# A change to a kernel

A Trainium2 kernel in raw Bass. Each change is traced through the code before it is run; then its result is given, and at the end why.

## The inputs

From the reference program:

~~~python
kernel_name = 'mk_gps_d1_gnn_r8_e12f5e'
~~~

The reference program's inputs, by name, type and shape:

~~~text
x: float32 [1250, 512]
src: int32 [41250]
dst: int32 [41250]
L0_gnn_W_self: float32 [512, 512]
L0_gnn_W_neigh: float32 [512, 512]
L0_gnn_b: float32 [512]
L0_mix_W_qkv: float32 [1536, 512]
L0_mix_b_qkv: float32 [1536]
L0_mix_W_out: float32 [512, 512]
L0_mix_b_out: float32 [512]
L0_ffn_router_w1: float32 [128, 512]
L0_ffn_router_b1: float32 [128]
L0_ffn_router_w2: float32 [8, 128]
L0_ffn_router_b2: float32 [8]
L0_ffn_norm_s_w: float32 [512]
L0_ffn_norm_s_b: float32 [512]
L0_ffn_norm_t_w: float32 [512]
L0_ffn_norm_t_b: float32 [512]
L0_ffn_sp_in_w: float32 [4, 1536, 512]
L0_ffn_sp_in_b: float32 [4, 1536]
L0_ffn_sp_out_w: float32 [4, 512, 512]
L0_ffn_sp_out_b: float32 [4, 512]
L0_ffn_tq_w: float32 [4, 512, 512]
L0_ffn_tq_b: float32 [4, 512]
L0_ffn_tk_w: float32 [4, 512, 512]
L0_ffn_tk_b: float32 [4, 512]
L0_ffn_tv_w: float32 [4, 512, 512]
L0_ffn_tv_b: float32 [4, 512]
L0_ffn_tp_w: float32 [4, 512, 512]
L0_ffn_tp_b: float32 [4, 512]
L0_ffn_cross_in_w: float32 [1536, 512]
L0_ffn_cross_in_b: float32 [1536]
L0_ffn_cross_out_w: float32 [512, 512]
L0_ffn_cross_out_b: float32 [512]
L0_ffn_norm_mlp_w: float32 [512]
L0_ffn_norm_mlp_b: float32 [512]
L0_ffn_mlp_w1: float32 [2048, 512]
L0_ffn_mlp_b1: float32 [2048]
L0_ffn_mlp_w2: float32 [512, 2048]
L0_ffn_mlp_b2: float32 [512]
~~~

## The kernel

This version passes the check below. Parts that the changes do not touch are left out, as marked.

~~~python
import numpy as np
from contextlib import ExitStack
import concourse.bass as bass
from concourse import mybir
F32 = mybir.dt.float32
F32R = mybir.dt.float32r
F16 = mybir.dt.float16
BF16 = mybir.dt.bfloat16
I32 = mybir.dt.int32
ACT = mybir.ActivationFunctionType
ALU = mybir.AluOpType
AX = mybir.AxisListType
NODES, D, HEADS, EXPERTS = 1250, 512, 8, 4
HD = D // HEADS
SCALE = HD ** -0.5
TOK = 125
NT = NODES // TOK
FB = D // 128
NP = 418
TP = 3 * NP
# ... lines 21 to 23 left out
NCH = EDGES // (ET * CH)
EPC = ET * CH
WIN = 32
NW = 40
# ... lines 28 to 31 left out
EPS = 1e-5
MLPQ = 4
BLK = FB * 128
V_GNN, V_MIX, V_MIXO = 0, 4, 16
V_SW, V_SB, V_TW, V_TB = 20, 24, 28, 32
V_CIN, V_COUT, V_MW, V_MB, V_M1, V_M2, V_R1 = 36, 48, 52, 56, 60, 76, 80
NVEC = 81
def slots_of(lengths):
    out = []
# ... lines 41 to 47 stand in the diff
        if SLOTS[k - d] == SLOTS[k]:
            return d
    return None
def since_in_loop(base, length, passes, r):
# ... lines 52 to 58 stand in the diff
AGG_OF, AGG_BANK = [0, 2, 3, 4], [0, 0, 3, 0]
RING = 4
OUT_BANK = 4
T_BANK, T_BANKS = 5, 3
AHEAD = 3
def score_plan(causal):
    plan, at = [], 1
    for n in range(2 * NT):
# ... lines 67 to 80 left out
        at = (at + count) % RING
# ... lines 82 to 84 left out
    for bank, first, n in pieces:
# ... lines 86 to 90 left out
def build(nc, A, out):
    ctx = ExitStack()
    with ctx:
        def sem(name):
            return ctx.enter_context(nc.semaphore(name))
        place = {"end": -(-nc.sbuf_base // 64) * 64}
        def sb(name, shape, dt, pos=None):
            pos = place["end"] if pos is None else pos
            size = 2 if dt in (F16, BF16) else 4
            for s in shape[1:]:
                size *= s
            place["end"] = pos + -(-size // 64) * 64
            assert place["end"] <= nc.sbuf_usable_end, name
            return nc.alloc_sbuf_tensor_at(name, shape, dt, offset=pos)
        ident = sb("ident", [128, 128], F32)
        identb = sb("identb", [128, 128], BF16)
        causal_mask = sb("causal_mask", [TOK, 3 * TOK], BF16)
        vecs = sb("vecs", [128, NVEC], F32)
# ... lines 109 to 112 left out
        w_raw = sb("w_raw", [128, 3, BLK], F32)
        w_hi = sb("w_hi", [128, 3, BLK], F32R)
        w_lo = sb("w_lo", [128, 3, BLK], F32R)
        xa_at = place["end"]
        xa_hi = sb("xa_hi", [128, FB, TP], F32R)
        xa_lo = sb("xa_lo", [128, FB, TP], F32R)
        xb_at = place["end"]
        xb_hi = sb("xb_hi", [128, FB, TP], F32R)
        xb_lo = sb("xb_lo", [128, FB, TP], F32R)
        feat_at = place["end"]
        feat = sb("feat", [128, FB, TP], F32)
        work_at = place["end"]
        tok_a = sb("tok_a", [TOK, NT, D], F32, work_at)
# ... lines 126 to 163 left out
        tok_b = sb("tok_b", [TOK, NT, D], F32, tok_b_at)
# ... lines 165 to 171 left out
        mean_col = sb("mean_col", [TOK, 1], F32)
        pooled = sb("pooled", [128, FB], F32)
        route = sb("route", [1, 64], F32)
# ... lines 175 to 181 stand in the diff
        q_stack = sb("q_stack", [128, 2, TP], F32R, work_at)
        k_hi = sb("k_hi", [128, 2, TP], F32R)
        k_lo = sb("k_lo", [128, 2, TP], F32R)
        v_feat = sb("v_feat", [128, TP], F32)
        v_tok = sb("v_tok", [TOK, NT, 2, 128], F32R)
        probs = sb("probs", [TOK, PROBS, NODES], F32)
        pt_hi = sb("pt_hi", [TOK, PT, 4 * TOK], F32R)
# ... lines 189 to 194 stand in the diff
        d_xt = nc.dram_tensor("d_xt", [2, 128, FB, TP], F32, kind="Internal").ap()
        s_const = sem("s_const")
        s_constv = sem("s_constv")
# ... lines 198 to 201 left out
        s_w_raw = [sem(f"s_w_raw{i}") for i in range(3)]
        s_w_split = sem("s_w_split")
        s_w_hi = sem("s_w_hi")
        s_w_used = sem("s_w_used")
        s_tr = sem("s_tr")
# ... lines 207 to 211 left out
        s_tmp = sem("s_tmp")
# ... lines 213 to 236 left out
        s_mixout = sem("s_mixout")
        s_x1 = sem("s_x1")
        s_st = sem("s_st")
# ... lines 240 to 246 stand in the diff
        s_route = sem("s_route")
        s_route_act = sem("s_route_act")
        s_ld_ev = sem("s_ld_ev")
# ... lines 250 to 268 left out
        s_o_half = sem("s_o_half")
        s_o = sem("s_o")
        s_xc_hi = sem("s_xc_hi")
# ... lines 272 to 295 stand in the diff
        NBATCH = [2 * sum(g + 1 if c else 5 for g in range(5)) for _, _, c in ATT]
        DELAY = [1, 0, 1]
        DELAY_DVE = [0, 0, 0]
# ... lines 299 to 351 left out
        def _(sp):
# ... lines 353 to 357 left out
            def weights(k, slot, ago, source):
                if ago is not None:
                    sp.wait_ge(s_w_split, k - ago + 1)
                sp.dma_start(w_raw[:, slot, :], source).then_inc(s_w_raw[slot], 16)
            def block_of(name, index):
                return A[name][bass.ds(index, 1), :, :].rearrange("o p n -> (o p) n")
# ... lines 364 to 386 left out
            for a, (name, base, _) in enumerate(ATT):
# ... lines 388 to 399 left out
                if a == 0:
                    sp.wait_ge(s_tr_act, 24)
                    sp.wait_ge(s_tmp, 24)
                    sp.dma_start(d_xt[0], f32(xb_hi[:, :, :])).then_inc(s_xt_st, 16)
                    sp.dma_start(d_xt[1], f32(xb_lo[:, :, :])).then_inc(s_xt_st, 16)
# ... lines 405 to 408 left out
                for j in range(4):
                    k = base + 12 + j
                    weights(k, SLOTS[k], since(k), block_of("w_" + name, first + 12 + j))
                if a == 0:
                    sp.wait_ge(s_w_used, base + 12)
# ... lines 414 to 432 stand in the diff
            pool.memset(ident[:, :], 0.0).then_inc(s_const, 1)
            pool.wait_ge(s_const, 1)
            pool.affine_select(out=ident[:, :], in_=ident[:, :], compare_op=ALU.not_equal, fill=1.0, base=0,
# ... lines 436 to 444 left out
            def carry_wait(column=20):
                return pool.tensor_tensor(pool_tick[:, column:column + 1], pool_tick[:, 21:22], pool_tick[:, 22:23], ALU.add)
            pool.memset(pool_tick[:, :], 0.0).then_inc(s_const, 1)
            pool.wait_ge(s_const, 9)
            def split(k, slot, ago, count):
                pool.wait_ge(s_w_raw[slot], 16 * count)
                if ago is not None:
                    pool.wait_ge(s_w_used, k - ago + 1)
                carry_wait()
# ... lines 454 to 459 stand in the diff
            def split_at(k):
                split(k, SLOTS[k], since(k), nth(k))
            def split_loop(base, length, i, r):
                per_pass = sum(x % 3 == r % 3 for x in range(length))
                split(base + length * i + r, r % 3, since_in_loop(base, length, 4, r), nth(base + r) + per_pass * i)
# ... lines 465 to 471 left out
            pool.wait_ge(s_x1, NT)
            pool.memset(mean_col[:, :], 1.0 / NODES).then_inc(s_const, 1)
            pool.iota(expert_no_i[:, :], [[0, 2], [1, EXPERTS]], base=-100, channel_multiplier=0).then_inc(s_const, 1)
            for a, (_, base, causal) in enumerate(ATT):
# ... lines 476 to 478 left out
                def prob(n, i):
                    pool.wait_ge(s_recip, 20 * (4 * a + i) + n + 1)
                    carry_wait(n)
                    p = probs[:, n % PROBS, 0:plan[n][0]]
                    pool.tensor_scalar(p, p, stats[:, n % PROBS, 7:8], 1.0, ALU.mult, ALU.mult).then_inc(s_prob, 1)
                with pool.Fori(0, 3) as i:
                    for n in range(10):
                        prob(n, i)
                    for r in range(3):
                        split_loop(base, 3, i + 1, r)
                    for n in range(10, 20):
                        prob(n, i)
# ... lines 491 to 503 stand in the diff
            flat = lambda ap: ap.rearrange("p (a n) -> p a n", a=3)
            act.wait_ge(s_constv, 2)
            def ln_root(n):
                act.wait_ge(s_ln, 8 * n + 3)
                act.activation(ln_r[:, 1, :], ln_r[:, 0, :], ACT.Sqrt).then_inc(s_ln_sqrt, 1)
            def banks_to_feature(base, targets):
                m = base
                for t0, nt in TB:
                    for f in range(FB):
                        act.wait_ge(s_tr, m + 1)
                        for x, (dst, sc, bi) in enumerate(targets):
                            o = dst[:, f, t0 * TOK:(t0 + nt) * TOK]
                            src = ps[:, 6 + m % 2, 0:nt * TOK]
                            if sc is None:
                                ins = act.activation(o, src, ACT.Copy)
                            else:
                                ins = act.activation(o, src, ACT.Identity, scale=vecs[:, sc + f:sc + f + 1],
                                                     bias=vecs[:, bi + f:bi + f + 1])
                        ins.then_inc(s_tr_act, 1)
                        m += 1
            ln_root(0)
            banks_to_feature(0, [(xa_hi, None, None)])
            act.activation(small[:, 6:7], small[:, 5:6], ACT.Copy).then_inc(s_win_free, 2)
# ... lines 527 to 542 left out
            with act.Fori(0, 4) as i:
                def mix_in(dst, bank, r, s):
                    act.wait_ge(s_w_used, W_MIX + 3 * i + (r + 1))
                    act.activation(flat(dst[:, :]), wide(bank), ACT.Identity,
                                   bias=vecs[:, bass.ds(V_MIX + 4 * r + i, 1)]).then_inc(s, 1)
# ... lines 548 to 568 left out
            for a, (name, base, causal) in enumerate(ATT):
# ... lines 570 to 574 left out
                with act.Fori(0, 4) as i:
                    P = 4 * a + i
                    act.wait_ge(s_w_used, base + 3 * i + 1)
                    for h in range(2):
                        lo = 64 * h
                        act.activation(flat(k_hi[lo:lo + 64, h, :]), ps[lo:lo + 64, 0:3, 0:NP], ACT.Identity,
                                       bias=bias[lo:lo + 64, bass.ds(b0 + i, 1)]).then_inc(s_k_hi, 1)
                    act.wait_ge(s_w_used, base + 3 * i + 2)
                    for h in range(2):
                        lo = 64 * h
                        act.activation(flat(q_stack[lo:lo + 64, h, :]), ps[lo:lo + 64, 3:6, 0:NP], ACT.Identity,
                                       bias=bias[lo:lo + 64, bass.ds(b0 + 4 + i, 1)]).then_inc(s_q_hi, 1)
# ... lines 587 to 594 left out
                    def half_out(g):
# ... lines 596 to 600 left out
                        act.activation(o_half[64 * h:64 * h + 64, :], ps[64 * (1 - h):64 * (1 - h) + 64, OUT_BANK, 0:2 * TOK],
                                       ACT.Copy).then_inc(s_o_half, 1)
                    act.wait_ge(s_w_used, base + 3 * i + 3)
                    v_bias = bias[:, bass.ds(b0 + 8 + i, 1)]
                    act.activation(v_feat[:, 2 * NP:TP], ps[:, 0, 0:NP], ACT.Identity, bias=v_bias)
                    act.activation(v_feat[:, 0:2 * NP].rearrange("p (a n) -> p a n", a=2), ps[:, 6:8, 0:NP],
                                   ACT.Identity, bias=v_bias).then_inc(s_v, 1)
# ... lines 608 to 618 left out
                    for what, m, g, b in order_behind(a, DELAY[a]):
                        if what == "s":
                            exps(m)
                        if what == "t":
                            act.wait_ge(s_pt, BASE_B[a] + nb * i + (m + 1))
                            if m >= PT:
                                act.wait_ge(s_pv, BASE_B[a] + nb * i + (m - PT + 1))
                            act.activation(pt_hi[:, m % PT, :], ps[0:TOK, T_BANK + m % T_BANKS, 0:4 * TOK], ACT.Copy)\
# ... lines 627 to 634 stand in the diff
                        act.wait_ge(s_xt_st, 32)
                        act.wait_ge(s_w_used, base + 12 + j + 1)
                        act.activation(flat(xb_hi[:, j, :]), wide(3 * (j % 2)), ACT.Identity,
                                       bias=sp_vecs[:, 12 + j:13 + j]).then_inc(s_pj_a, 1)
# ... lines 639 to 663 stand in the diff
            flat = lambda ap: ap.rearrange("p (a n) -> p a n", a=3)
            dve.memset(f32(xa_hi[:, :, NODES:TP]), 0.0)
            dve.memset(f32(xa_lo[:, :, NODES:TP]), 0.0)
            dve.memset(small[:, :], 0.0).then_inc(s_constv, 1)
            dve.wait_ge(s_const, 2)
            dve.tensor_copy(identb[:, :], ident[:, :]).then_inc(s_constv, 1)
            def norm(n, src, dst):
                for t in range(NT):
                    ins = dve.bn_stats(ln_stats[:, t, :], src[:, t, :])
                ins.then_inc(s_ln, 1)
                dve.wait_ge(s_ln, 8 * n + 1)
                for t in range(NT):
                    ins = dve.bn_aggr(ln_mv[:, t, :], ln_stats[:, t, :])
                ins.then_inc(s_ln, 1)
                dve.wait_ge(s_ln, 8 * n + 2)
                v, r, q, h = (ln_r[:, x, :] for x in range(4))
                dve.tensor_scalar(v, ln_mv[:, :, 1], EPS, None, ALU.add).then_inc(s_ln, 1)
                dve.wait_ge(s_ln_sqrt, n + 1)
                dve.reciprocal(q, r).then_inc(s_ln, 1)
                dve.wait_ge(s_ln, 8 * n + 4)
                dve.tensor_tensor(h, q, q, ALU.mult).then_inc(s_ln, 1)
                dve.wait_ge(s_ln, 8 * n + 5)
                dve.tensor_tensor(h, h, v, ALU.mult).then_inc(s_ln, 1)
                dve.wait_ge(s_ln, 8 * n + 6)
                dve.tensor_scalar(h, h, -0.5, 1.5, ALU.mult, ALU.add).then_inc(s_ln, 1)
                dve.wait_ge(s_ln, 8 * n + 7)
                dve.tensor_tensor(r, q, h, ALU.mult).then_inc(s_ln, 1)
                dve.wait_ge(s_ln, 8 * n + 8)
                for t in range(NT):
                    dve.tensor_scalar(dst[:, t, :], src[:, t, :], ln_mv[:, t, 0:1], ln_r[:, 1, t:t + 1],
                                      ALU.subtract, ALU.mult).then_inc(s_ln_done, 1)
            def banks_to_feature(base, targets):
                m = base
                for t0, nt in TB:
                    for f in range(FB):
                        dve.wait_ge(s_tr_act, m - GAP[base] + 1)
                        span = slice(t0 * TOK, (t0 + nt) * TOK)
                        src = ps[:, 6 + m % 2, 0:nt * TOK]
                        if targets[0][2] is None:
# ... lines 703 to 709 stand in the diff
                                ins = dve.tensor_scalar(norm_tmp[:, x, 0:nt * TOK], src, vecs[:, sc + f:sc + f + 1],
                                                        vecs[:, bi + f:bi + f + 1], ALU.mult, ALU.add)
                            ins.then_inc(s_tr_dve, 1)
                            dve.wait_ge(s_tr_dve, m - GAP[base] + 1)
                            for x, (hi, lo, sc, bi) in enumerate(targets):
                                ins = dve.tensor_tensor(lo[:, f, span], norm_tmp[:, x, 0:nt * TOK], f32(hi[:, f, span]),
                                                        ALU.subtract)
                                ins.then_inc(s_tmp, 1)
                        m += 1
# ... lines 719 to 865 left out
            for a, (name, base, causal) in enumerate(ATT):
# ... lines 867 to 871 left out
                with dve.Fori(0, 4) as i:
# ... lines 873 to 924 left out
                    for what, m, g, b in order_behind(a, DELAY_DVE[a]):
# ... lines 926 to 928 left out
                        if what == "t":
# ... lines 930 to 936 left out
                            dve.tensor_tensor(pt_lo[:, m % PT, :], ps[0:TOK, T_BANK + m % T_BANKS, 0:4 * TOK],
                                              f32(pt_hi[:, m % PT, :]), ALU.subtract).then_inc(s_pt_lo, 1)
                        if what == "o":
# ... lines 940 to 945 stand in the diff
                        .then_inc(s_xc_lo, 1)
                for j in range(FB):
                    bank = wide(3 * (j % 2))
                    if name == "sp":
                        dve.wait_ge(s_pj_a, j + 1)
                        dve.scalar_tensor_tensor(flat(xb_lo[:, j, :]), bank, sp_vecs[:, 12 + j:13 + j],
                                                 flat(f32(xb_hi[:, j, :])), ALU.add, ALU.subtract).then_inc(s_pj_d, 1)
                    if name == "tp":
                        dve.wait_ge(s_w_used, base + 12 + j + 1)
                        if j:
                            dve.wait_ge(s_pj_d, 4 + 3 * j)
                        dve.scalar_tensor_tensor(flat(proj_tmp[:, :]), bank, tp_vecs[:, 12 + j:13 + j],
                                                 flat(f32(xa_hi[:, j, :])), ALU.add, ALU.add).then_inc(s_pj_d, 1)
                        dve.wait_ge(s_pj_d, 4 + 3 * j + 1)
                        dve.tensor_tensor(proj_tmp[:, :], proj_tmp[:, :], f32(xa_lo[:, j, :]), ALU.add).then_inc(s_pj_d, 1)
# ... lines 961 to 992 stand in the diff
                pe.wait_ge(s_w_split, k + 1)
                parts = ((w_hi, x_hi), (w_hi, x_lo), (w_lo, x_hi))
                for c in range(FB):
                    for n, (w, x) in enumerate(parts):
                        for p in range(3):
                            ins = pe.matmul(ps[:, (bank + p) % 8, 0:NP], w[:, slot, 128 * c:128 * c + 128],
                                            x[:, c, NP * p:NP * p + NP], start=(first and c == 0 and n == 0),
                                            stop=(last and c == FB - 1 and n == 2))
                ins.then_inc(s_w_used, 1)
            def to_feature(base, norm_no, src):
                m = base
                for t0, nt in TB:
                    pe.wait_ge(s_ln_done, NT * norm_no + t0 + nt)
                    for f in range(FB):
                        if m - base >= 2:
                            pe.wait_ge(s_tr_dve, TRD[base] + (m - base) - 1)
                        for t in range(nt):
                            ins = pe.transpose(ps[:, 6 + m % 2, t * TOK:(t + 1) * TOK],
                                               src[:, t0 + t, 128 * f:128 * f + 128], ident[0:TOK, 0:TOK])
                        ins.then_inc(s_tr, 1)
                        m += 1
            def to_nodes(base, readers, read_base):
                for t in range(NT):
                    if t >= 2:
                        pe.wait_ge(readers, read_base + t - 1)
                    for f in range(FB):
                        ins = pe.transpose(ps[0:TOK, 6 + t % 2, 128 * f:128 * f + 128],
                                           feat[:, f, t * TOK:(t + 1) * TOK], ident[:, :])
                    ins.then_inc(s_tr, 1)
# ... lines 1022 to 1136 left out
            for a, (name, base, causal) in enumerate(ATT):
# ... lines 1138 to 1147 left out
                with pe.Fori(0, 4) as i:
# ... lines 1149 to 1188 left out
                    for what, m, g, b in order(a):
# ... lines 1190 to 1202 left out
                        if what == "p":
                            pe.wait_ge(s_pt_lo, BASE_B[a] + nb * i + (m + 1))
                            if b == 0 and g >= 1:
                                pe.wait_ge(s_o, 10 * P + g)
                            for x in range(2):
                                kt = 2 * b + x
                                for part in (pt_hi, pt_lo):
                                    ins = pe.matmul(ps[:, OUT_BANK, 0:2 * TOK], v_tok[:, kt, g // 5, :],
                                                    part[:, m % PT, 2 * TOK * x:2 * TOK * (x + 1)],
                                                    start=(kt == 0 and part is pt_hi),
# ... lines 1213 to 1247 stand in the diff
    g = {k: np.asarray(v) for k, v in inputs.items()}
    def blocks(w):
        o, n = w.shape[-2:]
        w = w.reshape(-1, o // 128, 128, n // 512, 4, 128)
        return w.transpose(0, 1, 3, 5, 4, 2)
    def flat(b):
        return np.ascontiguousarray(b).reshape(-1, 128, BLK)
    def columns(v):
        return np.swapaxes(v.reshape(v.shape[:-1] + (-1, 128)), -1, -2)
    def kqv(w):
        q, k, v = np.split(w, 3, axis=-2)
        return np.concatenate([k, q, v], axis=-2)
    def kqv_b(v):
# ... lines 1261 to 1268 stand in the diff
        "x": np.ascontiguousarray(g["x"]),
        "src": np.ascontiguousarray(g["src"]),
        "dst": np.ascontiguousarray(g["dst"]),
        "w_gnn": flat(np.stack([blocks(g["L0_gnn_W_self"])[0, :, 0], blocks(g["L0_gnn_W_neigh"])[0, :, 0]], axis=1)),
# ... lines 1273 to 1280 stand in the diff
            g[p + "norm_mlp_w"], g[p + "norm_mlp_b"], g[p + "mlp_b1"], g[p + "mlp_b2"], g[p + "router_b1"])], axis=1)),
        "v_sp": np.ascontiguousarray(np.concatenate([columns(kqv_b(g[p + "sp_in_b"])), columns(g[p + "sp_out_b"])], axis=2)),
        "v_tp": np.ascontiguousarray(np.concatenate([columns(g[p + n]) for n in ("tk_b", "tq_b", "tv_b", "tp_b")], axis=2)),
# ... lines 1284 to 1294 left out
~~~

## The check

Each version is built for the chip and then run in the instruction-level simulator with its race detector on. The run must end, and the outputs must be finite and agree with the reference within bounds. A version can fail by a data race, a semaphore race, a deadlock, NaN or inf, wrong values, a read of memory that it has not written, or a refusal by the build. The simulator fills memory that was never written with NaN and refuses most reads of bytes that still belong to an earlier tile. The race detector takes semaphore waits and drains, with what follows from them, as order. Queue order serves between TensorE's matmuls and transposes, except in the row-tile case below; on another engine it does not order a compute instruction's write after an earlier compute instruction's read, whatever the distance. It also counts as data races, when nothing orders them, two engines on one PSUM bank and 32-partition quadrant, reads included; two matmuls from different row tiles of one tiling mode into one bank and quadrant; and two Pool instructions in which different Q7 cores both read or both write the same 16 partitions, the cores being counted from each operand's start partition. A wait on an engine's compute instruction covers its earlier compute instructions. Most reads of SBUF or PSUM bytes last written under another tensor's name are refused, padding included.

## Change 1, to the kernel above

~~~diff
--- before.py
+++ after.py
@@ -41,7 +41,7 @@
     for n in lengths:
         out += [r % 3 for r in range(n)]
     return out
-STRETCH = [8] + [3] * 4 + [4] + ([3] * 4 + [4]) * 3 + [8] * 4
+STRETCH = [8] + [3] * 4 + [4] + ([3] * 4 + [4]) * 3
 SLOTS = slots_of(STRETCH)
 def since(k):
     for d in range(1, k + 1):
@@ -52,7 +52,11 @@
     return min(since(base + length * i + r) for i in range(passes))
 W_GNN, W_MIX, W_MIXO = 0, 8, 20
 W_SP, W_TP, W_CR, W_MLP = 24, 40, 56, 72
-assert len(SLOTS) == W_MLP + 32
+assert len(SLOTS) == W_MLP
+MLP_ORDER = [("up", 0), ("up", 1), ("down", 0), ("up", 2), ("down", 1), ("up", 3), ("down", 2), ("down", 3)]
+MLP_BLOCKS = [(kind, i, r) for kind, i in MLP_ORDER for r in range(4)]
+def block_no(kind, i, r):
+    return MLP_BLOCKS.index((kind, i, r))
 PROBS, PT = 5, 4
 ROUTE_STEPS = 10
 EDGE_KEYS, EDGE_INSIDE, EDGE_BOUNDS, EDGE_DONE = 9, 21, 25, 28
@@ -175,7 +179,6 @@
         expert_no = sb("expert_no", [1, 2 * EXPERTS], F32)
         expert_no_i = sb("expert_no_i", [1, 2 * EXPERTS], I32)
         route_i = sb("route_i", [1, 2], I32)
-        mlp_tmp = sb("mlp_tmp", [128, 2, TP], F32)
         xc_hi = sb("xc_hi", [128, FB, TP], F32R, work_at)
         xc_lo = sb("xc_lo", [128, FB, TP], F32R)
         proj_tmp = sb("proj_tmp", [128, TP], F32)
@@ -189,6 +192,31 @@
         pt_lo = sb("pt_lo", [TOK, PT, 4 * TOK], F32R)
         o_half = sb("o_half", [128, 2 * TOK], F32)
         stats = sb("stats", [TOK, PROBS, 8], F32)
+        oc_hi = sb("oc_hi", [128, FB, TP], F32R, xa_at)
+        oc_lo = sb("oc_lo", [128, FB, TP], F32R)
+        wout_hi = sb("wout_hi", [128, FB, D], F32R, xb_at)
+        wout_lo = sb("wout_lo", [128, FB, D], F32R)
+        tok_z = sb("tok_z", [TOK, NT, D], F32)
+        bias_out = sb("bias_out", [TOK, D], F32)
+        assert place["end"] <= feat_at
+        h2_hi = sb("h2_hi", [128, FB, TP], F32R, work_at)
+        h2_lo = sb("h2_lo", [128, FB, TP], F32R)
+        down_hi = sb("down_hi", [128, FB, D], F32R)
+        down_lo = sb("down_lo", [128, FB, D], F32R)
+        bend = sb("bend", [128, 4, 4 * TOK], F32)
+        x1_back = sb("x1_back", [TOK, 4, D], F32)
+        bias_down = sb("bias_down", [TOK, D], F32)
+        mlp_tmp = sb("mlp_tmp", [128, 2, TP], F32)
+        end_stats = sb("end_stats", [TOK, NT, 6], F32)
+        end_mv = sb("end_mv", [TOK, NT, 2], F32)
+        end_r = sb("end_r", [TOK, 4, NT], F32)
+        last_hi = sb("last_hi", [128, FB, D], F32R, work_at)
+        last_lo = sb("last_lo", [128, FB, D], F32R)
+        tok_x = sb("tok_x", [TOK, NT, D], F32, feat_at)
+        assert place["end"] <= work_at + 4 * FB * TP
+        hid_hi = [sb(f"hid_hi{x}", [128, FB, TP], F32R, at) for x, at in ((0, xa_at), (1, xb_at))]
+        hid_lo = [sb(f"hid_lo{x}", [128, FB, TP], F32R, at + 4 * FB * TP) for x, at in ((0, xa_at), (1, xb_at))]
+        down_w = lambda i: (down_hi, down_lo) if i < 3 else (last_hi, last_lo)
         ps = ctx.enter_context(nc.psum_tensor("ps", [128, 8, 512], F32))
         d_x1 = nc.dram_tensor("d_x1", [TOK, NT, D], F32, kind="Internal").ap()
         d_xn = nc.dram_tensor("d_xn", [TOK, NT, D], F32, kind="Internal").ap()
@@ -240,7 +268,6 @@
         s_st_xn = sem("s_st_xn")
         s_x_again = sem("s_x_again")
         s_xn_back = sem("s_xn_back")
-        s_x1_back = sem("s_x1_back")
         s_xt_st = sem("s_xt_st")
         s_xt_ld = sem("s_xt_ld")
         s_pool_mm = sem("s_pool_mm")
@@ -272,24 +299,38 @@
         s_xc_lo = sem("s_xc_lo")
         s_pj_a = sem("s_pj_a")
         s_pj_d = sem("s_pj_d")
-        s_zero = sem("s_zero")
-        s_b2 = sem("s_b2")
+        s_oc_hi = sem("s_oc_hi")
+        s_oc_lo = sem("s_oc_lo")
+        s_ld_bias = sem("s_ld_bias")
+        s_ld_down = sem("s_ld_down")
+        s_resid = sem("s_resid")
+        s_proj = sem("s_proj")
+        s_sum = sem("s_sum")
+        s_end = sem("s_end")
+        s_end_sqrt = sem("s_end_sqrt")
+        s_z = sem("s_z")
+        s_z_tr = sem("s_z_tr")
+        s_bend = sem("s_bend")
+        s_h2_hi = sem("s_h2_hi")
+        s_h2 = sem("s_h2")
+        s_x1_back = [sem(f"s_x1_back{x}") for x in range(2)]
+        s_base = sem("s_base")
+        s_m_raw = [sem(f"s_m_raw{x}") for x in range(3)]
+        s_m_hi = sem("s_m_hi")
+        s_m_split = sem("s_m_split")
+        s_up = sem("s_up")
+        s_down = sem("s_down")
         s_gelu = sem("s_gelu")
         s_hid_hi = sem("s_hid_hi")
         s_hid = sem("s_hid")
         s_acc = sem("s_acc")
-        s_sum2 = sem("s_sum2")
-        s_final = sem("s_final")
         s_out = sem("s_out")
         f32 = lambda ap: ap.bitcast(F32)
         TR1 = 12
         TR2 = TR1 + NT
         TR3 = TR2 + 12
-        TR4 = TR3 + NT
-        TR5 = TR4 + 12
-        TR6 = TR5 + NT
-        GAP = {0: 0, TR2: NT, TR4: 2 * NT}
-        TRD = {0: 0, TR2: 12, TR4: 24}
+        GAP = {0: 0, TR2: NT}
+        TRD = {0: 0, TR2: 12}
         TB = [(0, 4), (4, 4), (8, 2)]
         ATT = [
             ("sp", W_SP, False), ("tp", W_TP, True), ("cr", W_CR, False)]
@@ -414,19 +455,36 @@
                     sp.wait_ge(s_xt_st, 32)
                     sp.dma_start(f32(xa_hi[:, :, :]), d_xt[0]).then_inc(s_xt_ld, 16)
                     sp.dma_start(f32(xa_lo[:, :, :]), d_xt[1]).then_inc(s_xt_ld, 16)
-            sp.wait_ge(s_w_used, W_MLP)
+            sp.wait_ge(s_w_used, W_CR + 12)
             sp.wait_ge(s_st_xn, 16)
-            sp.dma_start(tok_b[:, :, :], d_xn).then_inc(s_xn_back, 16)
-            with sp.Fori(0, MLPQ) as i:
-                for r in range(8):
-                    weights(W_MLP + 8 * i + r, r % 3, since_in_loop(W_MLP, 8, 4, r), block_of("w_mlp", 8 * i + r))
-            sp.wait_ge(s_tr, TR5)
+            sp.dma_start(tok_z[:, :, :], d_xn).then_inc(s_xn_back, 16)
+            sp.dma_start(bias_out[:, :], A["bias_out"]).then_inc(s_ld_bias, 16)
+            def mlp_weights(n):
+                if n < 3:
+                    sp.wait_ge(s_w_split, W_CR + 16)
+                else:
+                    sp.wait_ge(s_m_split, n - 2)
+                sp.dma_start(w_raw[:, n % 3, :], block_of("w_mlp", n)).then_inc(s_m_raw[n % 3], 16)
+            for n in range(3):
+                mlp_weights(n)
+            sp.wait_ge(s_oc_lo, 3)
             sp.wait_ge(s_st, 16)
-            sp.dma_start(tok_b[:, :, :], d_x1).then_inc(s_x1_back, 16)
+            sp.dma_start(bias_down[:, :], A["bias_down"]).then_inc(s_ld_down, 16)
+            for x in range(2):
+                sp.dma_start(x1_back[:, 2 * x:2 * x + 2, :], d_x1[:, 2 * x:2 * x + 2, :]).then_inc(s_x1_back[x], 16)
+            for n in range(3, 8):
+                mlp_weights(n)
+                if n < 6:
+                    x = n - 1
+                    sp.wait_ge(s_base, 4 * (x - 1))
+                    sp.dma_start(x1_back[:, x % 2 * 2:x % 2 * 2 + 2, :], d_x1[:, 2 * x:2 * x + 2, :])\
+                        .then_inc(s_x1_back[x % 2], 16)
+            for n in range(8, len(MLP_BLOCKS)):
+                mlp_weights(n)
             out_dram = out.rearrange("(t p) d -> p t d", p=TOK)
             for t in range(0, NT, 2):
-                sp.wait_ge(s_final, t + 2)
-                sp.dma_start(out_dram[:, t:t + 2, :], tok_b[:, t:t + 2, :]).then_inc(s_out, 16)
+                sp.wait_ge(s_acc, 3 * NT + t + 2)
+                sp.dma_start(out_dram[:, t:t + 2, :], tok_x[:, t:t + 2, :]).then_inc(s_out, 16)
             sp.wait_ge(s_out, 16 * NT // 2)
         @block.gpsimd
         def _(pool):
@@ -454,6 +512,15 @@
                 pool.tensor_copy(w_hi[:, slot, :], w_raw[:, slot, :]).then_inc(s_w_hi, 1)
                 pool.wait_ge(s_w_hi, k + 1)
                 pool.tensor_tensor(w_lo[:, slot, :], w_raw[:, slot, :], f32(w_hi[:, slot, :]), ALU.subtract)\
+                    .then_inc(s_w_split, 1)
+            def split_out(j):
+                k = W_CR + 12 + j
+                pool.wait_ge(s_w_raw[SLOTS[k]], 16 * nth(k))
+                pool.wait_ge(s_w_used, W_CR + 12)
+                carry_wait()
+                pool.tensor_copy(wout_hi[:, j, :], w_raw[:, SLOTS[k], :]).then_inc(s_w_hi, 1)
+                pool.wait_ge(s_w_hi, k + 1)
+                pool.tensor_tensor(wout_lo[:, j, :], w_raw[:, SLOTS[k], :], f32(wout_hi[:, j, :]), ALU.subtract)\
                     .then_inc(s_w_split, 1)
             def nth(k):
                 return SLOTS[:k + 1].count(SLOTS[k])
@@ -491,13 +558,50 @@
                 for n in range(10):
                     prob(n, 3)
                 for j in range(3):
-                    split_at(base + 12 + j)
+                    split_out(j) if a == 2 else split_at(base + 12 + j)
                 for n in range(10, 20):
                     prob(n, 3)
-                split_at(base + 15)
-            with pool.Fori(0, MLPQ) as i:
-                for r in range(8):
-                    split_loop(W_MLP, 8, i, r)
+                split_out(3) if a == 2 else split_at(base + 15)
+            pool.wait_ge(s_xn_back, 16)
+            pool.wait_ge(s_ld_bias, 16)
+            for t in range(NT):
+                pool.tensor_tensor(tok_z[:, t, :], tok_z[:, t, :], bias_out[:, :], ALU.add).then_inc(s_resid, 1)
+            def split_mlp(n):
+                kind, i, r = MLP_BLOCKS[n]
+                pool.wait_ge(s_m_raw[n % 3], 16 * (n // 3 + 1))
+                if kind == "up":
+                    q = 4 * i + r
+                    hi, lo = w_hi[:, q % 3, :], w_lo[:, q % 3, :]
+                    if q >= 3:
+                        pool.wait_ge(s_up, q - 2)
+                else:
+                    hi, lo = (w[:, r, :] for w in down_w(i))
+                    if r == 0 and i in (1, 2):
+                        pool.wait_ge(s_down, NT * i)
+                    if r == 0 and i == 3:
+                        pool.wait_ge(s_up, 16)
+                pool.tensor_copy(hi, w_raw[:, n % 3, :]).then_inc(s_m_hi, 1)
+                pool.wait_ge(s_m_hi, n + 1)
+                pool.tensor_tensor(lo, w_raw[:, n % 3, :], f32(hi), ALU.subtract).then_inc(s_m_split, 1)
+            for n in range(3):
+                split_mlp(n)
+            for m in range(12):
+                t0, nt = TB[m // FB]
+                span = slice(t0 * TOK, (t0 + nt) * TOK)
+                pool.wait_ge(s_bend, m + 1)
+                pool.tensor_copy(h2_hi[:, m % FB, span], bend[:, m % 4, 0:nt * TOK]).then_inc(s_h2_hi, 1)
+            pool.wait_ge(s_ld_down, 16)
+            for n in range(3, 8):
+                split_mlp(n)
+                for t in (2 * n - 6, 2 * n - 5):
+                    x = t // 2
+                    pool.wait_ge(s_x1_back[x % 2], 16 * (x // 2 + 1))
+                    pool.wait_ge(s_z, t + 1)
+                    pool.tensor_tensor(tok_x[:, t, :], tok_x[:, t, :], x1_back[:, t % 4, :], ALU.add).then_inc(s_base, 1)
+                    pool.wait_ge(s_base, 2 * t + 1)
+                    pool.tensor_tensor(tok_x[:, t, :], tok_x[:, t, :], bias_down[:, :], ALU.add).then_inc(s_base, 1)
+            for n in range(8, len(MLP_BLOCKS)):
+                split_mlp(n)
         @block.scalar
         def _(act):
             wide = lambda b: ps[:, b:b + 3, 0:NP]
@@ -627,8 +731,13 @@
                                 .then_inc(s_pt_hi, 1)
                         if what == "o":
                             half_out(g)
+                act.wait_ge(s_o, 40 * (a + 1))
+                if name == "cr":
+                    for p in range(3):
+                        act.activation(oc_hi[:, :, NP * p:NP * p + NP], feat[:, :, NP * p:NP * p + NP], ACT.Copy)\
+                            .then_inc(s_oc_hi, 1)
+                    continue
                 for j in range(FB):
-                    act.wait_ge(s_o, 40 * (a + 1))
                     act.activation(xc_hi[:, j, :], feat[:, j, :], ACT.Copy).then_inc(s_xc_hi, 1)
                 for j in range(FB):
                     if name == "sp":
@@ -639,25 +748,32 @@
                     elif name == "tp":
                         act.wait_ge(s_pj_d, 4 + 3 * j + 2)
                         act.activation(xa_hi[:, j, :], proj_tmp[:, :], ACT.Copy).then_inc(s_pj_a, 1)
-                    else:
-                        act.wait_ge(s_w_used, base + 12 + j + 1)
-                        act.wait_ge(s_xc_lo, 4 * (a + 1))
-                        act.activation(flat(feat[:, j, :]), wide(3 * (j % 2)), ACT.Identity,
-                                       bias=vecs[:, V_COUT + j:V_COUT + j + 1]).then_inc(s_pj_a, 1)
-            ln_root(3)
-            banks_to_feature(TR4, [(xa_hi, V_MW, V_MB)])
-            act.wait_ge(s_zero, 1)
-            for j in range(FB):
-                act.activation(feat[:, j, :], feat[:, j, :], ACT.Identity, bias=vecs[:, V_M2 + j:V_M2 + j + 1])\
-                    .then_inc(s_b2, 1)
-            with act.Fori(0, MLPQ) as i:
-                for r in range(4):
-                    act.wait_ge(s_w_used, W_MLP + 8 * i + (r + 1))
-                    if r >= 2:
-                        act.wait_ge(s_hid, 4 * i + (r - 1))
-                    act.activation(flat(mlp_tmp[:, r % 2, :]), wide(3 * (r % 2)), ACT.Gelu,
-                                   bias=vecs[:, bass.ds(V_M1 + 4 * i + r, 1)]).then_inc(s_gelu, 1)
-                act.wait_ge(s_hid, 4 * i + 4)
+            def root(b):
+                t0, nt = TB[b]
+                act.wait_ge(s_end, 8 * b + 3)
+                act.activation(end_r[:, 1, t0:t0 + nt], end_r[:, 0, t0:t0 + nt], ACT.Sqrt).then_inc(s_end_sqrt, 1)
+            def bends(b):
+                nt = TB[b][1]
+                for f in range(FB):
+                    m = FB * b + f
+                    act.wait_ge(s_z_tr, m + 1)
+                    if m >= 4:
+                        act.wait_ge(s_h2, m - 3)
+                    act.activation(bend[:, m % 4, 0:nt * TOK], ps[:, 4 + m % 2, 0:nt * TOK], ACT.Identity,
+                                   scale=vecs[:, V_MW + f:V_MW + f + 1], bias=vecs[:, V_MB + f:V_MB + f + 1])\
+                        .then_inc(s_bend, 1)
+            root(0)
+            root(1)
+            bends(0)
+            root(2)
+            bends(1)
+            bends(2)
+            for q in range(4 * MLPQ):
+                act.wait_ge(s_up, q + 1)
+                if q >= 2:
+                    act.wait_ge(s_hid, q - 1)
+                act.activation(flat(mlp_tmp[:, q % 2, :]), wide(3 * (q % 2)), ACT.Gelu,
+                               bias=vecs[:, V_M1 + q:V_M1 + q + 1]).then_inc(s_gelu, 1)
         @block.vector
         def _(dve):
             wide = lambda b: ps[:, b:b + 3, 0:NP]
@@ -703,7 +819,7 @@
                             hi, lo = targets[0][:2]
                             dve.tensor_tensor(lo[:, f, span], src, f32(hi[:, f, span]), ALU.subtract).then_inc(s_tr_dve, 1)
                         else:
-                            written = {TR2: 0, TR4: 24}[base] + len(targets) * (m - base)
+                            written = len(targets) * (m - base)
                             if written:
                                 dve.wait_ge(s_tmp, written)
                             for x, (hi, lo, sc, bi) in enumerate(targets):
@@ -940,6 +1056,13 @@
                             out_tiles(g)
                     while late:
                         recip(late.pop(0)[0])
+                if name == "cr":
+                    for p in range(3):
+                        dve.wait_ge(s_oc_hi, p + 1)
+                        cols = slice(NP * p, NP * p + NP)
+                        dve.tensor_tensor(oc_lo[:, :, cols], feat[:, :, cols], f32(oc_hi[:, :, cols]), ALU.subtract)\
+                            .then_inc(s_oc_lo, 1)
+                    continue
                 for j in range(FB):
                     dve.wait_ge(s_xc_hi, 4 * a + j + 1)
                     dve.tensor_tensor(xc_lo[:, j, :], feat[:, j, :], f32(xc_hi[:, j, :]), ALU.subtract)\
@@ -961,32 +1084,83 @@
                         dve.wait_ge(s_pj_a, 4 + j + 1)
                         dve.tensor_tensor(xa_lo[:, j, :], proj_tmp[:, :], f32(xa_hi[:, j, :]), ALU.subtract)\
                             .then_inc(s_pj_d, 1)
-            dve.wait_ge(s_xn_back, 16)
-            for t in range(NT):
-                dve.wait_ge(s_tr, TR3 + t + 1)
-                dve.tensor_tensor(tok_a[:, t, :], ps[0:TOK, 6 + t % 2, :], tok_b[:, t, :], ALU.add).then_inc(s_x1, 1)
-            dve.memset(feat[:, :, :], 0.0).then_inc(s_zero, 1)
-            dve.wait_ge(s_x1, 2 * NT)
-            norm(3, tok_a, tok_b)
-            banks_to_feature(TR4, [(xa_hi, xa_lo, V_MW, V_MB)])
-            dve.wait_ge(s_b2, FB)
-            with dve.Fori(0, MLPQ) as i:
-                for r in range(4):
-                    dve.wait_ge(s_gelu, 4 * i + (r + 1))
-                    dve.tensor_copy(xb_hi[:, r, :], mlp_tmp[:, r % 2, :]).then_inc(s_hid_hi, 1)
-                    dve.wait_ge(s_hid_hi, 4 * i + (r + 1))
-                    dve.tensor_tensor(xb_lo[:, r, :], mlp_tmp[:, r % 2, :], f32(xb_hi[:, r, :]), ALU.subtract)\
-                        .then_inc(s_hid, 1)
-                for r in range(4):
-                    dve.wait_ge(s_w_used, W_MLP + 8 * i + (4 + r + 1))
-                    f = flat(feat[:, r, :])
-                    dve.tensor_tensor(f, wide(3 * (r % 2)), f, ALU.add).then_inc(s_acc, 1)
-            dve.wait_ge(s_x1_back, 16)
-            for t in range(NT):
-                dve.wait_ge(s_tr, TR5 + t + 1)
-                dve.tensor_tensor(tok_a[:, t, :], ps[0:TOK, 6 + t % 2, :], tok_a[:, t, :], ALU.add).then_inc(s_sum2, 1)
-                dve.wait_ge(s_sum2, t + 1)
-                dve.tensor_tensor(tok_b[:, t, :], tok_a[:, t, :], tok_b[:, t, :], ALU.add).then_inc(s_final, 1)
+            dve.memset(f32(h2_hi[:, :, NODES:TP]), 0.0)
+            dve.memset(f32(h2_lo[:, :, NODES:TP]), 0.0)
+            def summed(t):
+                dve.wait_ge(s_proj, t + 1)
+                dve.wait_ge(s_resid, t + 1)
+                dve.tensor_tensor(tok_x[:, t, :], ps[0:TOK, 6 + t % 2, :], tok_z[:, t, :], ALU.add).then_inc(s_sum, 1)
+                dve.wait_ge(s_sum, t + 1)
+                ins = dve.bn_stats(end_stats[:, t, :], tok_x[:, t, :])
+                if t + 1 in [t0 + nt for t0, nt in TB]:
+                    ins.then_inc(s_end, 1)
+            def spread(b):
+                t0, nt = TB[b]
+                dve.wait_ge(s_end, 8 * b + 1)
+                for t in range(t0, t0 + nt):
+                    ins = dve.bn_aggr(end_mv[:, t, :], end_stats[:, t, :])
+                ins.then_inc(s_end, 1)
+                dve.wait_ge(s_end, 8 * b + 2)
+                dve.tensor_scalar(end_r[:, 0, t0:t0 + nt], end_mv[:, t0:t0 + nt, 1], EPS, None, ALU.add).then_inc(s_end, 1)
+            def scaled(b):
+                t0, nt = TB[b]
+                v, r, q, h = (end_r[:, x, t0:t0 + nt] for x in range(4))
+                dve.wait_ge(s_end_sqrt, b + 1)
+                dve.reciprocal(q, r).then_inc(s_end, 1)
+                dve.wait_ge(s_end, 8 * b + 4)
+                dve.tensor_tensor(h, q, q, ALU.mult).then_inc(s_end, 1)
+                dve.wait_ge(s_end, 8 * b + 5)
+                dve.tensor_tensor(h, h, v, ALU.mult).then_inc(s_end, 1)
+                dve.wait_ge(s_end, 8 * b + 6)
+                dve.tensor_scalar(h, h, -0.5, 1.5, ALU.mult, ALU.add).then_inc(s_end, 1)
+                dve.wait_ge(s_end, 8 * b + 7)
+                dve.tensor_tensor(r, q, h, ALU.mult).then_inc(s_end, 1)
+                dve.wait_ge(s_end, 8 * b + 8)
+                for t in range(t0, t0 + nt):
+                    dve.tensor_scalar(tok_z[:, t, :], tok_x[:, t, :], end_mv[:, t, 0:1], end_r[:, 1, t:t + 1],
+                                      ALU.subtract, ALU.mult).then_inc(s_z, 1)
+            def rest(b):
+                t0, nt = TB[b]
+                span = slice(t0 * TOK, (t0 + nt) * TOK)
+                for f in range(FB):
+                    m = FB * b + f
+                    dve.wait_ge(s_h2_hi, m + 1)
+                    dve.tensor_tensor(h2_lo[:, f, span], bend[:, m % 4, 0:nt * TOK], f32(h2_hi[:, f, span]), ALU.subtract)\
+                        .then_inc(s_h2, 1)
+            for t in range(4):
+                summed(t)
+            spread(0)
+            summed(4)
+            scaled(0)
+            for t in range(5, 8):
+                summed(t)
+            spread(1)
+            summed(8)
+            scaled(1)
+            summed(9)
+            spread(2)
+            rest(0)
+            scaled(2)
+            rest(1)
+            rest(2)
+            for kind, i in MLP_ORDER:
+                if kind == "up":
+                    for r in range(4):
+                        q = 4 * i + r
+                        if r == 0 and i >= 2:
+                            dve.wait_ge(s_down, NT * (i - 1))
+                        dve.wait_ge(s_gelu, q + 1)
+                        dve.tensor_copy(hid_hi[i % 2][:, r, :], mlp_tmp[:, q % 2, :]).then_inc(s_hid_hi, 1)
+                        dve.wait_ge(s_hid_hi, q + 1)
+                        dve.tensor_tensor(hid_lo[i % 2][:, r, :], mlp_tmp[:, q % 2, :], f32(hid_hi[i % 2][:, r, :]),
+                                          ALU.subtract).then_inc(s_hid, 1)
+                else:
+                    for t in range(NT):
+                        dve.wait_ge(s_down, NT * i + t + 1)
+                        if i == 0:
+                            dve.wait_ge(s_base, 2 * t + 2)
+                        dve.tensor_tensor(tok_x[:, t, :], ps[0:TOK, 6 + t % 2, :], tok_x[:, t, :], ALU.add)\
+                            .then_inc(s_acc, 1)
         @block.tensor
         def _(pe):
             def linear(k, slot, x_hi, x_lo, bank, first=True, last=True):
@@ -1213,35 +1387,86 @@
                                                     stop=(kt == kts - 1 and part is pt_lo))
                             ins.then_inc(s_pv, 1)
                     pe.wait_ge(s_o, 10 * P + 10)
+                if name == "cr":
+                    break
                 pe.wait_ge(s_xc_lo, 4 * (a + 1))
                 for j in range(FB):
                     if j >= 2:
                         if name == "sp":
                             pe.wait_ge(s_pj_d, j - 1)
-                        elif name == "tp":
+                        else:
                             pe.wait_ge(s_pj_d, 4 + 3 * (j - 2) + 1)
+                    linear(base + 12 + j, SLOTS[base + 12 + j], xc_hi, xc_lo, 3 * (j % 2))
+            def rows_by(bank, x_hi, x_lo, t, hi, lo):
+                for c in range(FB):
+                    for n, (x, w) in enumerate(((x_hi, hi), (x_hi, lo), (x_lo, hi))):
+                        ins = pe.matmul(ps[0:TOK, bank, :], x[:, c, t * TOK:(t + 1) * TOK], w[:, c, :],
+                                        start=(c == 0 and n == 0), stop=(c == FB - 1 and n == 2))
+                return ins
+            def proj(t):
+                if t in (0, 3, 6):
+                    pe.wait_ge(s_oc_lo, t // 3 + 1)
+                if t >= 2:
+                    pe.wait_ge(s_sum, t - 1)
+                rows_by(6 + t % 2, oc_hi, oc_lo, t, wout_hi, wout_lo).then_inc(s_proj, 1)
+            def turn(b):
+                t0, nt = TB[b]
+                pe.wait_ge(s_z, t0 + nt)
+                for f in range(FB):
+                    m = FB * b + f
+                    if m >= 2:
+                        pe.wait_ge(s_bend, m - 1)
+                    for t in range(nt):
+                        ins = pe.transpose(ps[:, 4 + m % 2, t * TOK:(t + 1) * TOK], tok_z[:, t0 + t, 128 * f:128 * f + 128],
+                                           ident[0:TOK, 0:TOK])
+                    ins.then_inc(s_z_tr, 1)
+            def up(q, p):
+                for c in range(FB):
+                    for n, (w, x) in enumerate(((w_hi, h2_hi), (w_hi, h2_lo), (w_lo, h2_hi))):
+                        ins = pe.matmul(ps[:, 3 * (q % 2) + p, 0:NP], w[:, q % 3, 128 * c:128 * c + 128],
+                                        x[:, c, NP * p:NP * p + NP], start=(c == 0 and n == 0),
+                                        stop=(c == FB - 1 and n == 2))
+                return ins
+            pe.wait_ge(s_w_split, W_CR + 16)
+            for t in range(7):
+                proj(t)
+            turn(0)
+            for t in range(7, NT):
+                proj(t)
+            turn(1)
+            pe.wait_ge(s_m_split, 2)
+            pe.wait_ge(s_h2, 4)
+            up(0, 0)
+            up(1, 0)
+            turn(2)
+            pe.wait_ge(s_h2, 8)
+            up(0, 1)
+            pe.wait_ge(s_bend, 12)
+            up(1, 1)
+            pe.wait_ge(s_h2, 12)
+            up(0, 2).then_inc(s_up, 1)
+            up(1, 2).then_inc(s_up, 1)
+            for kind, i in MLP_ORDER:
+                if kind == "up":
+                    for r in range(4):
+                        q = 4 * i + r
+                        if q < 2:
+                            continue
+                        pe.wait_ge(s_m_split, block_no(kind, i, r) + 1)
+                        pe.wait_ge(s_gelu, q - 1)
+                        for p in range(3):
+                            ins = up(q, p)
+                        ins.then_inc(s_up, 1)
+                else:
+                    pe.wait_ge(s_m_split, block_no(kind, i, 3) + 1)
+                    pe.wait_ge(s_hid, 4 * i + 4)
+                    for t in range(NT):
+                        u = NT * i + t
+                        if u >= 2:
+                            pe.wait_ge(s_acc, u - 1)
                         else:
-                            pe.wait_ge(s_pj_a, 8 + j - 1)
-                    linear(base + 12 + j, SLOTS[base + 12 + j], xc_hi, xc_lo, 3 * (j % 2))
-            pe.wait_ge(s_pj_a, 12)
-            to_nodes(TR3, s_x1, NT)
-            to_feature(TR4, 3, tok_b)
-            pe.wait_ge(s_tmp, 36)
-            with pe.Fori(0, MLPQ) as i:
-                for r in range(4):
-                    if r >= 2:
-                        pe.wait_ge(s_gelu, 4 * i + (r - 1))
-                    linear(W_MLP + 8 * i + r, r % 3, xa_hi, xa_lo, 3 * (r % 2))
-                for r in range(4):
-                    if r < 2:
-                        pe.wait_ge(s_gelu, 4 * i + (r + 3))
-                    else:
-                        pe.wait_ge(s_acc, 4 * i + (r - 1))
-                    if r == 0:
-                        pe.wait_ge(s_hid, 4 * i + 4)
-                    linear(W_MLP + 8 * i + 4 + r, (4 + r) % 3, xb_hi, xb_lo, 3 * (r % 2))
-                pe.wait_ge(s_acc, 4 * i + 4)
-            to_nodes(TR5, s_sum2, 0)
+                            pe.wait_ge(s_sum, NT)
+                        rows_by(6 + t % 2, hid_hi[i % 2], hid_lo[i % 2], t, *down_w(i)).then_inc(s_down, 1)
 def kernel(**inputs):
     import concourse.bacc as bacc
     from concourse.bass_utils import run_bass_kernel_spmd
@@ -1261,8 +1486,10 @@
         q, k, w = np.split(v, 3, axis=-1)
         return np.concatenate([k, q, w], axis=-1)
     p = "L0_ffn_"
-    w1 = blocks(g[p + "mlp_w1"])[0, :, 0].reshape(MLPQ, 4, 128, 4, 128)
-    w2 = blocks(g[p + "mlp_w2"])[0].transpose(1, 0, 2, 3, 4)
+    w1 = blocks(g[p + "mlp_w1"])[0, :, 0].reshape(4 * MLPQ, 128, BLK)
+    w2 = g[p + "mlp_w2"].T.reshape(4 * MLPQ, 128, D)
+    w_mlp = np.stack([(w1 if kind == "up" else w2)[4 * i + r] for kind, i, r in MLP_BLOCKS])
+    across = lambda v: np.ascontiguousarray(np.broadcast_to(v, (TOK, D)))
     experts = lambda qkv, o: np.ascontiguousarray(np.concatenate([qkv, o], axis=1)).reshape(-1, 128, BLK)
     e4 = lambda w: blocks(w).reshape(EXPERTS, -1, 128, BLK)
     arrays = {
@@ -1273,8 +1500,10 @@
         "w_mix": flat(blocks(np.concatenate([kqv(g["L0_mix_W_qkv"]), g["L0_mix_W_out"]]))),
         "w_sp": experts(e4(kqv(g[p + "sp_in_w"])), e4(g[p + "sp_out_w"])),
         "w_tp": experts(e4(np.concatenate([g[p + "tk_w"], g[p + "tq_w"], g[p + "tv_w"]], axis=1)), e4(g[p + "tp_w"])),
-        "w_cr": flat(blocks(np.concatenate([kqv(g[p + "cross_in_w"]), g[p + "cross_out_w"]]))),
-        "w_mlp": flat(np.concatenate([w1, w2], axis=1)),
+        "w_cr": np.concatenate([flat(blocks(kqv(g[p + "cross_in_w"]))), g[p + "cross_out_w"].T.reshape(FB, 128, D)]),
+        "w_mlp": w_mlp,
+        "bias_out": across(g[p + "cross_out_b"]),
+        "bias_down": across(g[p + "mlp_b2"]),
         "vecs": np.ascontiguousarray(np.concatenate([columns(v) for v in (
             g["L0_gnn_b"], kqv_b(g["L0_mix_b_qkv"]), g["L0_mix_b_out"], g[p + "norm_s_w"], g[p + "norm_s_b"],
             g[p + "norm_t_w"], g[p + "norm_t_b"], kqv_b(g[p + "cross_in_b"]), g[p + "cross_out_b"],
~~~

### Trace

1. Hunks in order.
 - `STRETCH` loses `[8] * 4`; `MLP_ORDER`, `MLP_BLOCKS`, `block_no` are added (32 blocks).
 - SBUF: `mlp_tmp` moves. New `oc_*` at `xa_at`; `wout_*`, `tok_z`, `bias_out` at `xb_at`; `h2_*`, `down_*`, `bend`, `x1_back`, `bias_down`, `end_*` at `work_at`; `last_*` at `work_at`; `tok_x` at `feat_at`; `hid_*` at `xa_at` and `xb_at`.
 - Semaphores: the old tail's `s_zero`, `s_b2`, `s_sum2` and `s_final` are dropped and a new set is added; `GAP` and `TRD` shrink.
 - SP: loads of `tok_z`, biases, `x1_back` and 32 MLP blocks; stores from `tok_x`.
 - Pool: `split_out`, bias and residual adds, `split_mlp`, `h2_hi` copies.
 - ACT: `oc_hi`, `root`, `bends`, Gelu.
 - DVE: `oc_lo`, padding memsets, `summed`, `spread`, `scaled`, `rest`, hidden splits, accumulation into `tok_x`.
 - PE: `proj` and down in banks 6/7, `turn` in 4/5, `up` in 0-2 and 3-5.
 - Host: weight layouts and two broadcast biases.

2. Weight counts. `STRETCH` sums to 8 + 12 + 4 + 48 = 72 = `W_MLP`, so the assert holds. Cross-attention blocks 68 to 71 use slots 0, 1, 2, 0. Block 71 formerly needed `s_w_used` 69, which no longer arrives. `split_out` replaces that wait with `pool.wait_ge(s_w_used, W_CR + 12)` = 68, reached by the last kqv linear. SP's wait for block 71 is `s_w_split` 69, given by `split_out(0)`. This closes without a deadlock.

3. MLP block flow. SP block 0 waits `s_w_split` 72, given by `split_out(3)`. Block 3 waits `s_m_split` 1, block 31 waits 29. Pool's split n waits `16 * (n // 3 + 1)` on slot n%3: 16 for n=0, 176 for n=31; slot 31%3=1 has had 11 loads, 176. `w_hi` slot q%3 waits `s_up` q-2. Down 1 and 2 wait `s_down` 10 and 20. Down 3 waits `s_up` 16, and all ups precede down 2 in the order. No cycle shows.

4. PSUM. `turn(2)` uses banks 4 and 5. `up(1, 0)` writes bank 3 before it, and `up(1, 1)` writes bank 4 only after `pe.wait_ge(s_bend, 12)`. `proj(t)` reuses bank 6 + t%2 after `s_sum` t-1, and `proj(2)` waits 1. The first two down tiles wait `s_sum` 10, later ones `s_acc` u-1. Each chain has `start` only on its first matmul, and one chain is open per bank. Bank use closes. The [125, 512] output is exactly 2 KiB.

5. The `xb_at` region in bytes. `wout_hi` 8192 + `wout_lo` 8192 + `tok_z` 20480 + `bias_out` 2048 = 38912. `xb_hi` is 4·1254·4 = 20064, rounded to 20096, and two make 40192. The first assert holds. `tok_z` is loaded after `s_w_used` 68, when PE has finished with `xb`.

6. The `work_at` region, as offsets. `h2_hi` 0, `h2_lo` 20096, `down_hi` 40192, `down_lo` 48384, `bend` 56576, `x1_back` 64576, `bias_down` 72768, `mlp_tmp` 74816, `end_stats` 84864, ending at 85440. `last_hi` and `last_lo` take 0 to 16384, inside `h2_hi`. Does the padding read by `up` have a writer? `dve.memset(f32(h2_hi[:, :, NODES:TP]), 0.0)` and its twin write it under the right name. They follow `s_oc_hi` 3, hence `s_o` 120, after the attention operands are consumed. This closes.

7. `tok_x` at `feat_at`. `feat` is 20064 bytes, padded to 20096, and `work_at = place["end"]` stands directly after it, so `work_at` = `feat_at` + 20096. `tok_x` is 10·512·4 = 20480 bytes, so it ends at `work_at` + 384. The assert `place["end"] <= work_at + 4 * FB * TP` allows up to `work_at` + 20064 and does not catch this. Row t=9 starts at 18432, so columns 416 to 511 of `tok_x[:, 9, :]` are the same bytes as `h2_hi[:, 0, 0:96]`, and later as `last_hi[:, 0, 0:96]`.

8. Does something order the two uses? DVE writes the row in `summed(9)`, which waits `s_proj` 10, `s_resid` 10. Pool writes `h2_hi[:, 0, 0:500]` at m=0 after `s_bend` 1. That comes from ACT's `bends(0)`, from `turn(0)`, from `s_z` 4, from `scaled(0)`, which stands before `summed(9)` on DVE. So Pool's copy is not behind `summed(9)`. In the other direction, `proj(9)` waits `s_sum` 8 and stands behind the wait of `proj(6)` for `s_oc_lo` 3, and `s_resid` 10 precedes the copy on Pool. None of these waits on `s_h2_hi`. DVE's first wait on that semaphore is in `rest(0)`, after `summed(9)`. The two writes are unordered on partitions 0-124: a data race on every schedule.

9. Lifetimes show that this is not only a detector matter. `tok_x` row 9 must live until the output store, while `h2_hi` is read by every `up`. In `scaled(2)`, `tok_x[:, 9, :]` is read, possibly after Pool's copy. Later Pool adds `x1_back` into row 9, overwriting 96 columns of `h2_hi`. Then `last_hi` overwrites row 9 before the final accumulation. Wrong values, or a refused read under another name, would follow.

10. An earlier place: `tok_x` row 0 over `feat`. `summed(0)` writes bytes 0 to 2047, which is `feat[:, 0, 0:512]`. DVE's `oc_lo` for p=1 reads `feat` columns 418 to 835, so columns 418 to 511 are shared. `summed(0)` waits `s_proj` 1, and `proj(0)` waits only `s_oc_lo` 1. `s_resid` 1 comes through loads gated by `s_w_used` 68 and `s_st_xn`. No printed wait before this write covers the completion of `oc_lo` p=1, and DVE queue order does not serve for a write after a read under the check. This is a second unordered pair of the same class, met earlier.

11. Remaining places. `bend` has four slots, reused after `s_h2` m-3, and m=4 waits 1. `x1_back` pair x=2 waits `s_base` 4, the end of tiles 0 and 1. `hid_*` for i=2 waits `s_down` 10. Gelu reuses `mlp_tmp` after `s_hid` q-1. The host order of `w_mlp` matches `block_no`. Pool touches no PSUM. These close.

12. Weighing. The first fault met is step 10's write after read. The firmest is step 8: 384 bytes shared by `tok_x` row 9 and `h2_hi`, written by DVE and Pool with no order. Both are data races, and the name and value faults of step 9 come after that unordered pair. The forecast is a data race.

Verdict before the run: it fails with a data race (chance of passing: 3 in 100).

### Result

The version failed with a data race.

~~~text
RaceCondition: Single-core race (core 0)
WRITE(tok_x_146) without proper synchronization with prior op READ(feat_64) which is DVE instruction #2845, but this WRITE is only synchronized with DVE instructions through #2844.
Prior Instruction I-6194 : DVE TensorTensor wait:S[s_oc_hi]>=2 out=[dt.float32r@oc_lo_128_set+418:[[5016, 128], [1254, 4], [1, 418]]] in=[dt.float32@feat_64_set+418:[[5016, 128], [1254, 4], [1, 418]], dt.float32@oc_hi_127_set+418:[[5016, 128], [1254, 4], [1, 418]]] op=AluOpType.subtract  update:S[s_oc_lo]++1
Current Instruction I-6201 : DVE TensorTensor wait:S[s_resid]>=1 out=[dt.float32@tok_x_146_set:[[5120, 125], [1, 512]]] in=[dt.float32@ps_set+3072:[[4096, 125], [1, 512]], dt.float32@tok_z_131_set:[[5120, 125], [1, 512]]] op=AluOpType.add  update:S[s_sum]++1
~~~

## Trying a fix

Step 10 found this fault. Prior I-6194 is DVE #2845, the `oc_lo` subtraction for p=1, reading `feat` from element 418. Current I-6201 is `summed(0)` writing `tok_x`, ordered only through #2844. DVE must wait for `s_oc_lo` 3. Steps 7 to 9 require `tok_x` clear of `h2_hi` and `last_hi`. Also, `root(1)` before `bends(0)` closes a deadlock through `proj(7)`.

~~~diff
--- before.py
+++ after.py
@@ -200,5 +200,7 @@
         bias_out = sb("bias_out", [TOK, D], F32)
         assert place["end"] <= feat_at
-        h2_hi = sb("h2_hi", [128, FB, TP], F32R, work_at)
+        tok_x = sb("tok_x", [TOK, NT, D], F32, feat_at)
+        h2_at = place["end"]
+        h2_hi = sb("h2_hi", [128, FB, TP], F32R, h2_at)
         h2_lo = sb("h2_lo", [128, FB, TP], F32R)
         down_hi = sb("down_hi", [128, FB, D], F32R)
@@ -211,8 +213,7 @@
         end_mv = sb("end_mv", [TOK, NT, 2], F32)
         end_r = sb("end_r", [TOK, 4, NT], F32)
-        last_hi = sb("last_hi", [128, FB, D], F32R, work_at)
+        last_hi = sb("last_hi", [128, FB, D], F32R, h2_at)
         last_lo = sb("last_lo", [128, FB, D], F32R)
-        tok_x = sb("tok_x", [TOK, NT, D], F32, feat_at)
-        assert place["end"] <= work_at + 4 * FB * TP
+        assert place["end"] <= h2_at + 4 * FB * TP
         hid_hi = [sb(f"hid_hi{x}", [128, FB, TP], F32R, at) for x, at in ((0, xa_at), (1, xb_at))]
         hid_lo = [sb(f"hid_lo{x}", [128, FB, TP], F32R, at + 4 * FB * TP) for x, at in ((0, xa_at), (1, xb_at))]
@@ -764,6 +765,6 @@
                         .then_inc(s_bend, 1)
             root(0)
+            bends(0)
             root(1)
-            bends(0)
             root(2)
             bends(1)
@@ -1085,4 +1086,5 @@
                         dve.tensor_tensor(xa_lo[:, j, :], proj_tmp[:, :], f32(xa_hi[:, j, :]), ALU.subtract)\
                             .then_inc(s_pj_d, 1)
+            dve.wait_ge(s_oc_lo, 3)
             dve.memset(f32(h2_hi[:, :, NODES:TP]), 0.0)
             dve.memset(f32(h2_lo[:, :, NODES:TP]), 0.0)
~~~

The wait covers all three `feat` reads before `tok_x` is written. The shift by 384 bytes separates `tok_x` from `h2_hi` and `last_hi`; the region ends at 85824, below the 87680 that the attention tensors reach from `work_at`. With `bends(0)` first, `turn(0)` gets `s_bend` 1 and `proj(7)` follows, so `root(1)` can pass. The main risk is a further unordered reuse that rests on left-out attention lines. A pass is likelier than not. Chance of passing: 77 in 100.

The patched version passed the check.

The run confirms that the reported race is gone and that no other fault shows in the simulator; the patched version was not run on a chip. The wait cures the fault. It holds the padding memsets and `summed(0)` until the p=2 subtraction has completed, while `proj(0)` may still start at `s_oc_lo` 1. `summed(0)` shares bytes only with the p=0 and p=1 reads; the p=2 read shares bytes with row 1, which `summed(1)` writes. No run tested the 384-byte move or the swap of `root(1)` and `bends(0)` alone.

## Why change 1 failed

The deciding rule is the check's: queue order on DVE does not order a write after an earlier read. Before the change the cross-attention projection wrote `feat` from ACT, behind `act.wait_ge(s_xc_lo, 4 * (a + 1))`, which covered all four subtractions that read it.

On a chip this pair is likely harmless. The Trainium skill's page on PSUM gives VectorE's queue as strict FIFO and its page on VectorE a pipeline flush between ops, and the p=2 subtraction and two memsets stand between. The hazard that the VectorE page measures is read-after-write.

The cycle behind it follows another rule: each engine takes its own waits in program order. `root(1)` needs `summed(7)`, so it needs `proj(7)`. That stands behind `turn(0)`, whose third transpose group waits for `s_bend` 1 from `bends(0)`, placed after `root(1)`.

The trace in hindsight. The forecast was right. Step 10 decided it and names the reported pair.

Step 8 is false in "a data race on every schedule". With `root(1)` before `bends(0)` on ACT the program deadlocks (not run, as the race came first), so Pool's first `h2_hi` copy is never reached.

Step 12's "The firmest is step 8" and "Both are data races" fail likewise; the firmest was step 10. The wrong values or refused read that step 9 says "would follow" lie behind the same deadlock and are not reached either. Step 3's "No cycle shows" did not cover this cycle.

The 384-byte overlap of step 7 is real by the code's arithmetic. The patched version has neither it nor the cycle.

To carry over. When a buffer is laid over one that has just been read in pieces, check that the waits before each write cover every read whose bytes it overlaps, not only the piece the matmul needed; under the check an engine's own queue order does not serve for this outside TensorE. When two engines' phases are interleaved, follow each ring-reuse wait back through the program order of every engine it passes through, and look for a cycle.
